# A change to a kernel

A Trainium2 kernel in Tile for eight cores. Each change is traced through the code before it is run; then its result is given, and at the end why.

## The inputs

From the reference program:

~~~python
kernel_name = 'mk_decoder_postln_d1_seqx_r8_e80d7c'
~~~

The reference program's inputs, by name, type and shape, before any split over the cores:

~~~text
x: bfloat16 [8, 256, 128]
ctx_1024: bfloat16 [8, 256, 128]
L0_attn_ln_scale: bfloat16 [128]
L0_attn_ln_bias: bfloat16 [128]
L0_attn_qkv_kernel: bfloat16 [128, 3, 1024]
L0_attn_out_kernel: bfloat16 [1024, 128]
L0_xattn_Wq: bfloat16 [128, 128]
L0_xattn_Wk: bfloat16 [128, 128]
L0_xattn_Wv: bfloat16 [128, 128]
L0_xattn_gru_wih: bfloat16 [384, 128]
L0_xattn_gru_whh: bfloat16 [384, 128]
L0_xattn_gru_bih: bfloat16 [384]
L0_xattn_gru_bhh: bfloat16 [384]
L0_xattn_slot_norm_w: bfloat16 [128]
L0_xattn_input_norm_w: bfloat16 [128]
L0_ffn_w_g: bfloat16 [128, 8]
L0_ffn_c_fc: bfloat16 [8, 128, 512]
L0_ffn_c_proj: bfloat16 [8, 512, 128]
~~~

## The kernel

This version passes the check below.

~~~python
from contextlib import ExitStack
import ml_dtypes
import numpy as np
from concourse import bass, mybir
from concourse.replica_groups import get_cc_xor_peer_info
BF = mybir.dt.bfloat16
F32 = mybir.dt.float32
FR = mybir.dt.float32r
U32 = mybir.dt.uint32
A = mybir.AluOpType
ACT = mybir.ActivationFunctionType
X = mybir.AxisListType.X
SH = ("core_a", "core_b", "hbm")
def input_shard_spec():
    return {"x": (None, SH, None), "ctx_1024": (SH, None, None)}
def _consts():
    q = np.arange(128)
    grp = (q % 32) // 8
    s = q % 8
    k = np.arange(32)
    ml = np.zeros((128, 128), np.float32)
    mr = np.zeros((128, 32), np.float32)
    for b in range(4):
        ml[b] = grp == b
        mr[b] = np.where(k // 8 == b, 0.0, -1e10)
    for a in range(8):
        ml[4 + a] = s == a
        mr[4 + a] = np.where(k % 8 <= a, 0.0, -1e10)
    mr = np.tile(np.repeat(mr, 8, axis=1), (1, 2))
    key = 2 * (q % 64) + q // 64
    strict = (key[:, None] < key[None, :]).astype(np.float32)
    brow = np.zeros((128, 128), np.float32)
    brow[:2] = 1.0
    e = np.zeros((128, 2), np.float32)
    e[0] = np.float32(ml_dtypes.bfloat16(1e-6))
    e[1] = np.float32(1e-6) - e[0]
    return np.concatenate([ml, mr, strict, brow, e], axis=1).astype(ml_dtypes.bfloat16)
def kernel(tc, ins, outs):
    nc = tc.nc
    out = outs[0]
    V, S, G, T = nc.vector, nc.scalar, nc.gpsimd, nc.tensor
    i = {k.replace("L0_", ""): v for k, v in ins.items()}
    ctab = nc.inline_tensor(_consts(), name="ctab")
    with tc.sbuf_pool(name="w", bufs=1) as wp, ExitStack() as es:
        pools = ExitStack()
        es.enter_context(pools)
        pp = pools.enter_context(tc.psum_pool(name="ps", bufs=4))
        pd = pools.enter_context(tc.psum_pool(name="pd", bufs=2))
        def sb(shape, dt, name):
            return wp.tile(shape, dt, name=name)
        def ps(name, dt=F32):
            return pp.tile([128, 512 if dt == F32 else 1024], dt, name=name, tag="ps")
        def ps2(name):
            return pd.tile([128, 2, 512], F32, name=name, tag="pd")
        sched = tc.manual_schedule(engines={mybir.EngineType.PE, mybir.EngineType.Activation, mybir.EngineType.DVE, mybir.EngineType.Pool})
        sched.__enter__()
        ARS, LNEXP, EXP, GELU = "abs_reciprocal_sqrt_and_small", "natural_log_exp_and_others", "exp_and_others", "gelu_and_others"
        S.preload_act_table_set(ARS)
        epst = sb([128, 3], F32, "epst")
        for n, v in enumerate((1e-6, 1e-5, 64e-5)):
            V.memset(epst[:, n:n + 1], v)
        xs = sb([128, 2, 128], BF, "xs")
        nc.sync.dma_start(out=xs[:], in_=i["x"].rearrange("s (p t) d -> (s p) t d", t=2))
        cb = sb([128, 898], BF, "cb")
        idn = sb([128, 128], BF, "idn")
        mL, mR = cb[:, 0:128], cb[:, 128:640]
        strict, brow, epsr = cb[:, 640:768], cb[:, 768:896], cb[:, 896:898]
        lnr = [sb([2, 128], BF, f"lnr{n}") for n in range(2)]
        lnv = sb([128, 4], F32, "lnv")
        def lnload(n, e=G):
            nm = ["attn_ln_scale", "attn_ln_bias", "xattn_slot_norm_w", "xattn_input_norm_w"][n]
            e.dma_start(out=lnr[n // 2][n % 2:n % 2 + 1, :], in_=i[nm].rearrange("(o p) -> o p", o=1))
        lnload(0)
        lnload(1, nc.sync)
        wqkv = sb([128, 3, 1024], BF, "wqkv")
        for n in range(3):
            if n == 2:
                nc.sync.dma_start(out=cb[:], in_=ctab[:, :])
            nc.sync.dma_start(out=wqkv[:, n], in_=i["attn_qkv_kernel"][:, n])
        ctx = sb([128, 2, 128], BF, "ctx")
        nc.sync.dma_start(out=ctx[:], in_=i["ctx_1024"].rearrange("o (p t) d -> (o p) t d", t=2))
        wo = sb([128, 8, 128], BF, "wo")
        nc.sync.dma_start(out=wo[:], in_=i["attn_out_kernel"].rearrange("(t p) d -> p t d", p=128))
        wi = sb([128, 6, 128], BF, "wi")
        nc.sync.dma_start(out=wi[:, 0:3], in_=i["xattn_gru_wih"].rearrange("(t p) d -> p t d", p=128))
        nc.sync.dma_start(out=wi[:, 3:6], in_=i["xattn_gru_whh"].rearrange("(t p) d -> p t d", p=128))
        fc = sb([128, 8, 512], BF, "fc")
        pj = sb([128, 8, 4, 128], BF, "pj")
        def ffn_load(h):
            S.dma_start(out=fc[:, 4 * h:4 * h + 4], in_=i["ffn_c_fc"][4 * h:4 * h + 4].rearrange("e d h -> d e h"))
            S.dma_start(out=pj[:, 4 * h:4 * h + 4].rearrange("p e t d -> p (e t) d"),
                        in_=i["ffn_c_proj"][4 * h:4 * h + 4].rearrange("e (t p) d -> p (e t) d", p=128))
        mhalf = sb([128, 2], F32, "mhalf")
        V.memset(mhalf[:], -0.5)
        V.memset(idn[:], 1.0)
        ones = sb([128, 512], BF, "ones")
        V.memset(ones[:], 1.0)
        brs = sb([1, 384], BF, "brs")
        bh = sb([128, 384], BF, "bh")
        V.memset(bh[:], 0.0)
        stepf = sb([8, 8], BF, "stepf")
        V.memset(stepf[:], 1.0)
        gA = sb([128, 8, 128], BF, "gA")
        gB = sb([64, 8, 256], BF, "gB")
        rhs2 = sb([8, 16], BF, "rhs2")
        V.memset(rhs2[:], 0.0)
        vw = sb([128, 2, 386], BF, "vw")
        V.memset(vw[:, :, 0:2], 1.0)
        pid = nc.vector.partition_id()
        G.affine_select(out=idn[:], in_=idn[:], pattern=[[1, 128]], compare_op=A.is_equal, fill=0.0, base=0, channel_multiplier=-1)
        iot = sb([128, 8], F32, "iot")
        G.iota(iot[:], pattern=[[1, 8]], base=0, channel_multiplier=0, allow_small_or_imprecise_dtypes=True)
        G.affine_select(out=stepf[:], in_=stepf[:], pattern=[[1, 8]], compare_op=A.is_gt, fill=0.0, base=0, channel_multiplier=-1)
        w3 = sb([128, 3, 128], BF, "w3")
        wg = sb([128, 8], BF, "wg")
        class LN:
            def __init__(self, src, name, eps, outt, lnexp=False):
                self.__dict__.update(src=src, name=name, eps=eps, outt=outt, lnexp=lnexp)
            def alloc(self):
                self.st = [sb([128, 6], F32, f"{self.name}st{t}") for t in range(2)]
                self.mv = sb([128, 2, 2], F32, f"{self.name}mv")
                self.ve = sb([128, 2], F32, f"{self.name}ve")
                self.r = sb([128, 2], F32, f"{self.name}r")
            def st1(self, t):
                V.bn_stats(out=self.st[t][:], in_=self.src[:, t])
            def ag(self, t):
                V.bn_aggr(out=self.mv[:, t], in_=self.st[t][:])
            def rstd(self):
                var = self.mv[:, :, 1]
                if self.lnexp:
                    S.activation(self.ve[:], var, ACT.Ln, bias=self.eps)
                    S.activation(self.r[:], self.ve[:], ACT.Exp, scale=-0.5)
                else:
                    S.activation(self.r[:], var, ACT.Abs_reciprocal_sqrt, bias=self.eps)
            def stats2(self):
                self.alloc()
                for f in (self.st1, self.ag):
                    for t in range(2):
                        f(t)
                self.rstd()
            def apply(self, t):
                V.tensor_scalar(self.outt[:, t], self.src[:, t], self.mv[:, t, 0:1], self.r[:, t:t + 1], op0=A.subtract, op1=A.mult)
        L = [ps2(f"L{hf}") for hf in range(2)]
        def heat(n, dst, c=512):
            for _ in range(n):
                T.matmul(dst[:, 0:c], lhsT=ones[:, 0:128], rhs=ones[:, 0:c], start=True, stop=True)
        heat(6, ps("warm"))
        xn = sb([128, 2, 128], BF, "xn")
        plv = ps("plv", BF)
        xT = sb([128, 2, 16, 8], BF, "xT")
        ln = LN(xs, "l0", epst[:, 0:1], xn)
        ln.stats2()
        S.preload_act_table_set(LNEXP)
        T.transpose(plv[:, 0:2], lnr[0][:], idn[0:2, 0:2])
        pv_ = []
        for t in range(2):
            ln.apply(t)
            p = ps(f"pxT{t}", BF)
            T.transpose(p[:, 0:128], xn[:, t], idn[:])
            pv_.append(p[:, 0:128].rearrange("p (s j) -> p j s", s=8))
        V.tensor_copy(lnv[:, 0:2], plv[:, 0:2])
        heat(2, L[0][:, 0])
        V.tensor_scalar(xT[:, 0], pv_[0], lnv[:, 0:1], lnv[:, 1:2], op0=A.mult, op1=A.add)
        S.activation(xT[:, 1], pv_[1], ACT.Identity, scale=lnv[:, 0:1], bias=lnv[:, 1:2])
        idr = sb([128, 128], FR, "idr")
        V.tensor_copy(idr[:], idn[:])
        epsf = sb([128, 2], F32, "epsf")
        V.tensor_copy(epsf[:], epsr)
        lnload(2)
        lnload(3)
        for n, nm in enumerate(["Wq", "Wk", "Wv"]):
            G.dma_start(out=w3[:, n], in_=i["xattn_" + nm][:, :])
        bih, bhh = i["xattn_gru_bih"], i["xattn_gru_bhh"]
        G.dma_start(out=brs[0:1, 0:384], in_=bih.rearrange("(o p) -> o p", o=1))
        G.dma_start(out=bh[0:1, :], in_=bhh.rearrange("(o p) -> o p", o=1))
        G.dma_start(out=wg[:], in_=i["ffn_w_g"][:, :])
        x1 = sb([128, 2, 128], BF, "x1")
        cnt_all = sb([8, 16], BF, "cnt_all")
        cnt = sb([1, 16], BF, "cnt")
        G.memset(gB[:], 0.0)
        before = sb([8, 1], BF, "before")
        cc = es.enter_context(tc.collective(replica_groups=[list(range(8))], shared_outs=[x1[:], cnt_all[:], gA[:], gB[:]], sems=4))
        r1, r2, r3, r4 = cc.sems
        xTf = xT[:].rearrange("p t j s -> p (t j s)")
        qT = sb([128, 8, 256], BF, "qT")
        kTa = sb([128, 8, 256], BF, "kTa")
        va = sb([128, 2, 1024], BF, "va")
        E = sb([128, 2, 2, 32, 8], BF, "E")
        En = sb([128, 2, 2, 32, 8], BF, "En")
        PT = sb([128, 2, 2, 8, 32], BF, "PT")
        nm = sb([128, 2, 2, 8], BF, "nm")
        sm = sb([128, 2, 2, 8], F32, "sm")
        rs = sb([128, 2, 2, 8], BF, "rs")
        def proj1(w, n, eng):
            p = ps("pqk")
            for m in range(2):
                T.matmul(p[:, m * 256:m * 256 + 256], lhsT=wqkv[:, w, (2 * n + m) * 128:(2 * n + m) * 128 + 128], rhs=xTf, start=True, stop=True)
            d = (qT, kTa)[w][:, 2 * n:2 * n + 2].rearrange("p a b -> p (a b)")
            if eng == "a":
                S.copy(d, p[:])
            else:
                V.tensor_copy(d, p[:])
        def linit(hf):
            for par in range(2):
                T.matmul(L[hf][:, par, 0:256], lhsT=mL, rhs=mR[:, 0:256], start=True, stop=False, skip_group_check=True)
        def proj_v(t, n):
            p = ps("pv")
            T.matmul(p[:], lhsT=xTf[:, t * 128:t * 128 + 128], rhs=wqkv[:, 2, n * 512:n * 512 + 512], start=True, stop=True)
            S.copy(va[:, t, n * 512:n * 512 + 512], p[:])
        def logits(hf):
            for h4 in range(4):
                for t in range(2):
                    for gq in range(4):
                        for par in range(2):
                            c = t * 128 + gq * 32
                            o = L[hf][32 * gq:32 * gq + 32, par, 0:256].rearrange("p (k u) -> p u k", u=8)
                            T.matmul(o[:, t * 4 + h4], lhsT=qT[64 * par:64 * par + 64, hf * 4 + h4, c:c + 32],
                                     rhs=kTa[64 * par:64 * par + 64, hf * 4 + h4, c:c + 32], start=False, stop=False,
                                     skip_group_check=True, tile_position=(64 * par, 32 * gq))
        def mx(hf):
            Lh = L[hf][:, :, 0:256]
            V.tensor_reduce(out=nm[:, hf], in_=Lh.rearrange("p a (k u) -> p a u k", u=8), axis=X, op=A.max, negate=True)
        def sub(hf):
            Lh = L[hf][:, :, 0:256]
            for par in range(2):
                T.matmul(Lh[:, par].rearrange("p (k u) -> p k u", u=8), lhsT=idn[:],
                         rhs=nm[:, hf, par].unsqueeze(1).to_broadcast([128, 32, 8]), start=False, stop=True, skip_group_check=True)
        def ex(hf):
            S.activation(E[:, hf].rearrange("p a k u -> p a (k u)"), L[hf][:, :, 0:256], ACT.Exp, scale=0.125)
        def nsum(hf):
            V.tensor_reduce(out=sm[:, hf], in_=E[:, hf].rearrange("p a k u -> p a u k"), axis=X, op=A.add)
        def norm(hf):
            with nc.allow_low_precision(reason="softmax weights are rounded to bf16"):
                V.reciprocal(rs[:, hf], sm[:, hf])
            for par in range(2):
                V.tensor_tensor(En[:, hf, par], E[:, hf, par], rs[:, hf, par].unsqueeze(1).to_broadcast([128, 32, 8]), op=A.mult)
            V.transpose(PT[:, hf].rearrange("p a u q -> p (a u) q"), En[:, hf].rearrange("p a k u -> p a u k"))
        cms = sb([128, 2], F32, "cms")
        cme = sb([128, 2], F32, "cme")
        cjunk = sb([128, 128], BF, "cjunk")
        ctn = sb([128, 2, 128], BF, "ctn")
        cr = sb([128, 2], F32, "cr")
        proj1(0, 0, "a")
        proj1(1, 0, "v")
        proj1(0, 1, "v")
        proj1(1, 1, "a")
        linit(0)
        proj1(0, 2, "a")
        for t in range(2):
            S.activation(cjunk[:], ctx[:, t], ACT.Square, scale=128 ** -0.5, accum_out=cms[:, t:t + 1])
        G.tensor_scalar(cme[:], cms[:], 1e-6, None, op0=A.add)
        G.tensor_tensor(cr[:], cme[:], mhalf[:], op=A.pow)
        for t in range(2):
            G.tensor_scalar(ctn[:, t], ctx[:, t], cr[:, t:t + 1], None, op0=A.mult)
        logits(0)
        mx(0)
        proj1(1, 2, "v")
        proj1(0, 3, "a")
        proj1(1, 3, "v")
        sub(0)
        ex(0)
        linit(1)
        proj_v(0, 0)
        ffn_load(0)
        logits(1)
        nsum(0)
        mx(1)
        proj_v(0, 1)
        proj_v(1, 0)
        sub(1)
        norm(0)
        ex(1)
        proj_v(1, 1)
        ffn_load(1)
        nsum(1)
        norm(1)
        pre = pd.tile([128, 2, 1024], BF, name="pre", tag="pd")
        for n in range(6):
            T.transpose(pre[:, 0, n * 128:n * 128 + 128], wi[:, n], idn[:])
        for t in range(2):
            T.transpose(pre[:, 1, t * 128:t * 128 + 128], ctn[:, t], idn[:])
        T.transpose(pre[:, 1, 256:258], lnr[1][:], idn[0:2, 0:2])
        wT = sb([128, 768], BF, "wT")
        S.copy(wT[:], pre[:, 0, 0:768])
        C = [ps(f"C{gq}") for gq in range(4)]
        cT = sb([128, 2, 2, 4, 8, 16], BF, "cT")
        def av(hf):
            for t in range(2):
                for h4 in range(4):
                    for par in range(2):
                        for gq in range(4):
                            o = ((hf * 2 + t) * 4 + h4) * 32
                            h = 2 * (hf * 4 + h4) + par
                            T.matmul(C[gq][64 * par:64 * par + 64, o:o + 32], lhsT=va[32 * gq:32 * gq + 32, t, h * 64:h * 64 + 64],
                                     rhs=PT[32 * gq:32 * gq + 32, hf, par, t * 4 + h4], start=True, stop=True,
                                     skip_group_check=True, tile_position=(32 * gq, 64 * par))
            for gq in range(4):
                d = cT[:, hf, :, :, :, 4 * gq:4 * gq + 4].rearrange("p t h s j -> p (t h) j s")
                sr = C[gq][:, hf * 256:hf * 256 + 256].rearrange("p (h j s) -> p h j s", h=8, j=4)
                if gq % 2 and hf == 1:
                    V.tensor_copy(d, sr)
                else:
                    S.copy(d, sr)
        av(0)
        pA = pd.tile([128, 2, 512], F32, name="pA", tag="pd")
        heat(1, pA[:, 1])
        T.matmul(pA[:, 0, 0:128], lhsT=w3[:, 1], rhs=w3[:, 0], start=True, stop=True)
        T.matmul(pA[:, 0, 128:512], lhsT=w3[:, 2], rhs=wT[:, 0:384], start=True, stop=True)
        heat(3, pA[:, 1])
        av(1)
        heat(1, pA[:, 1])
        AB = sb([128, 512], BF, "AB")
        S.copy(AB[:], pA[:, 0])
        V.tensor_copy(lnv[:, 2:4], pre[:, 1, 256:258])
        V.tensor_scalar(lnv[:, 2:3], lnv[:, 2:3], float(128 ** -0.5), None, op0=A.mult)
        pnT = sb([128, 256], BF, "pnT")
        S.activation(pnT[:], pre[:, 1, 0:256], ACT.Copy, scale=lnv[:, 3:4])
        y1 = sb([128, 2, 128], F32, "y1")
        x1s = sb([128, 2, 128], BF, "x1s")
        ln = LN(y1, "l1", epst[:, 1:2], x1s, lnexp=True)
        for t in range(2):
            p = ps("po")
            for hf in range(2):
                for h4 in range(4):
                    T.matmul(p[:, 0:128], lhsT=cT[:, hf, t, h4].rearrange("p s j -> p (s j)"), rhs=wo[:, hf * 4 + h4], start=hf + h4 == 0, stop=hf + h4 == 4)
            V.tensor_tensor(y1[:, t], p[:, 0:128], xs[:, t], op=A.add)
        ln.alloc()
        for f in (ln.st1, ln.ag):
            for t in range(2):
                f(t)
        pK = pd.tile([128, 2, 512], F32, name="pK", tag="pd")
        T.matmul(pK[:, 0, 0:256], lhsT=AB[:, 0:128], rhs=pnT[:], start=True, stop=True)
        kT = sb([128, 256], BF, "kT")
        S.activation(kT[:], pK[:, 0, 0:256], ACT.Copy, scale=lnv[:, 2:3])
        ln.rstd()
        S.preload_act_table_set(EXP)
        pvw = pd.tile([128, 2, 512], F32, name="pvw", tag="pd")
        for t in range(2):
            T.matmul(pvw[:, t, 0:384], lhsT=ones[0:1, 0:128], rhs=brs[0:1, 0:384], start=True, stop=False)
            T.matmul(pvw[:, t, 0:384], lhsT=pnT[:, t * 128:t * 128 + 128], rhs=AB[:, 128:512], start=False, stop=True)
        T.matmul(pK[:, 1, 0:384], lhsT=ones[0:1, 0:128], rhs=brs[0:1, 0:384], start=True, stop=True)
        heat(5, ps("hx"))
        ln.apply(0)
        ln.apply(1)
        n1 = cc.remote_dma_broadcast_einops(x1[:].rearrange("p t d -> p (t d)"), x1s[:].rearrange("p t d -> p (t d)"),
                                            remote_sem=r1, rearrange="R (S p) f -> S (R p) f")
        for t in range(2):
            S.copy(vw[:, t, 2:258], pvw[:, t, 0:256])
            S.activation(vw[:, t, 258:386], pvw[:, t, 256:384], ACT.Copy, scale=2.0)
        epsb = sb([128, 386], BF, "epsb")
        V.tensor_copy(epsb[:, 0:2], epsr)
        V.tensor_scalar(epsb[:, 2:258], pK[:, 1, 0:256], epsf[:, 0:1], None, op0=A.mult)
        V.tensor_scalar(epsb[:, 258:386], pK[:, 1, 256:384], epsf[:, 0:1], 2.0, op0=A.mult, op1=A.mult)
        V.tensor_copy(before[:], stepf[:, bass.ds(pid, 1)])
        pools.close()
        pp = pools.enter_context(tc.psum_pool(name="pt", bufs=7))
        wb = pools.enter_context(tc.psum_pool(name="pw", bufs=1))
        warm = wb.tile([128, 512], F32, name="warm2", tag="pw")
        cc.wait_inc(r1, n1, acquire=[x1[:]])
        h = [x1[:, t] for t in range(2)]
        junk = sb([128, 128], BF, "junk")
        y2 = sb([128, 2, 128], F32, "y2")
        x2 = sb([128, 2, 128], BF, "x2")
        ln = LN(y2, "l2", epst[:, 2:3], x2)
        ln.alloc()
        bhs = [bh] + [sb([128, 384], BF, f"bhs{k}") for k in range(2)]
        ms, r, ph = {}, {}, {}
        def rms(it, t):
            if t == 0:
                ms[it] = sb([128, 2], F32, f"ms{it}")
                r[it] = sb([128, 2], FR, f"r{it}")
            V.tensor_tensor_reduce(junk[:], h[t], h[t], 1.0 / 128, 1e-6 * 4 ** it, A.mult, A.add, ms[it][:, t:t + 1])
            G.tensor_tensor(r[it][:, t:t + 1], ms[it][:, t:t + 1], mhalf[:, 0:1], op=A.pow)
        def tr(it, t):
            if t == 0:
                ph[it] = [ps(f"phT{k}", BF) for k in range(2)]
            T.transpose(ph[it][t][:, 0:128], h[t], idn[:])
        for t in range(2):
            rms(0, t)
            tr(0, t)
        x18 = sb([128, 2, 128], F32, "x18")
        for k in range(2):
            G.tensor_tensor(bhs[k + 1][:], bhs[k][:], bhs[k][:], op=A.add)
        for it in range(3):
            n_ = f"i{it}"
            hT = sb([128, 256], BF, n_ + "hT")
            psc = [ps(f"psc{mt}") for mt in range(2)]
            for t in range(2):
                S.copy(hT[:, t * 128:t * 128 + 128], ph[it][t][:, 0:128])
                for mt in range(2):
                    T.matmul(psc[mt][:, t * 128:t * 128 + 128], lhsT=kT[:, mt * 128:mt * 128 + 128], rhs=hT[:, t * 128:t * 128 + 128], start=True, stop=True, skip_group_check=True)
                if t == 0:
                    heat(1, warm, 256)
            sc = sb([128, 512], F32, n_ + "sc")
            for mt in range(2):
                S.copy(sc[:, mt * 256:mt * 256 + 256], psc[mt][:, 0:256])
            prb = ps("prb")
            gh = sb([128, 2, 384], F32, n_ + "gh")
            pgh = [ps(f"pgh{t}") for t in range(2)]
            def ghm(t, a):
                if a == 0:
                    T.matmul(pgh[t][:, 0:384], lhsT=brow, rhs=bhs[it][:], start=True, stop=False, skip_group_check=True)
                else:
                    T.matmul(pgh[t][:, 0:384], lhsT=hT[:, t * 128:t * 128 + 128], rhs=wT[:, 384:768], start=False, stop=True, skip_group_check=True)
            ghm(0, 0)
            for t in range(2):
                T.matmul(prb[:, t * 128:t * 128 + 128], lhsT=r[it][:, t:t + 1].to_broadcast([128, 128]), rhs=idr[:], start=True, stop=True)
            ghm(0, 1)
            ghm(1, 0)
            ghm(1, 1)
            Em = sb([128, 2, 256], BF, n_ + "Em")
            zm = sb([128, 2], F32, n_ + "zm")
            rz = sb([128, 2], F32, n_ + "rz")
            Ep = sb([128, 2, 256], BF, n_ + "Ep")
            pg = [ps(f"pg{t}") for t in range(2)]
            for mt in range(2):
                mxt = sb([128, 2], F32, f"{n_}mx{mt}")
                ss = psc[mt][:, 0:256]
                V.tensor_tensor_reduce(ss, sc[:, mt * 256:mt * 256 + 256], prb[:, 0:256], 1.0, -3.0e38, A.mult, A.max, mxt[:, 0:1])
                V.tensor_scalar(mxt[:, 1:2], mxt[:, 0:1], -1.0, None, op0=A.mult)
                S.activation(Em[:, mt], ss, ACT.Exp, bias=mxt[:, 1:2], accum_out=zm[:, mt:mt + 1])
            for t in range(2):
                S.activation(gh[:, t], pgh[t][:, 0:384], ACT.Copy, scale=0.5 ** it)
            for mt in range(2):
                V.reciprocal(rz[:, mt:mt + 1], zm[:, mt:mt + 1])
                V.tensor_scalar(Ep[:, mt], Em[:, mt], rz[:, mt:mt + 1], None, op0=A.mult)
            for t in range(2):
                T.matmul(pg[t][:, 2:386], lhsT=brow, rhs=epsb[:, 2:386], start=True, stop=False, skip_group_check=True)
            heat(1, warm)
            for t in range(2):
                T.matmul(prb[:, 256 + t:257 + t], lhsT=brow, rhs=epsb[:, 0:1], start=t == 0, stop=False, skip_group_check=True)
            for mt in range(2):
                for t in range(2):
                    T.matmul(prb[:, 256 + t:257 + t], lhsT=Ep[:, mt, t * 128:t * 128 + 128], rhs=vw[:, mt, 0:1], start=False, stop=mt == 1, skip_group_check=True)
                for t in range(2):
                    T.matmul(pg[t][:, 2:386], lhsT=Ep[:, mt, t * 128:t * 128 + 128], rhs=vw[:, mt, 2:386], start=False, stop=mt == 1, skip_group_check=True)
            heat(8, warm)
            hn_ = [sb([128, 128], BF, f"{n_}h{t}") for t in range(2)]
            def two(c, dt, nm):
                return [sb([128, c], dt, f"{n_}{nm}{t}") for t in range(2)]
            tz, P, nn, om, nw, tzh = two(256, BF, "tz"), two(128, F32, "P"), two(128, BF, "nn"), two(128, BF, "om"), two(128, BF, "nw"), two(128, BF, "tzh")
            zh = two(128, BF if it < 2 else F32, "zh")
            de2 = sb([128, 2], F32, n_ + "de")
            de = [de2[:, t:t + 1] for t in range(2)]
            k2 = 2.0 ** it
            base = h
            if it == 2:
                S.activation(x18[:], x1[:], ACT.Copy, scale=8.0)
                for t in range(2):
                    G.tensor_tensor(x18[:, t], x18[:, t], h[t], op=A.add)
                base = [x18[:, t] for t in range(2)]
            V.reciprocal(de2[:], prb[:, 256:258])
            for t in range(2):
                V.scalar_tensor_tensor(pg[t][:, 2:258], pg[t][:, 2:258], de[t], gh[:, t, 0:256], op0=A.mult, op1=A.add)
                S.activation(tz[t][:], pg[t][:, 2:258], ACT.Tanh, scale=0.5)
                G.tensor_tensor(tzh[t][:], tz[t][:, 128:256], h[t], op=A.mult)
                G.tensor_tensor(zh[t][:], tzh[t][:], base[t], op=A.add)
            for t in range(2):
                V.scalar_tensor_tensor(P[t][:], tz[t][:, 0:128], 1.0, gh[:, t, 256:384], op0=A.add, op1=A.mult)
                V.tensor_scalar(om[t][:], tz[t][:, 128:256], -k2, k2, op0=A.mult, op1=A.add)
                V.scalar_tensor_tensor(pg[t][:, 258:386], pg[t][:, 258:386], de[t], P[t][:], op0=A.mult, op1=A.add)
                S.activation(nn[t][:], pg[t][:, 258:386], ACT.Tanh, scale=0.5)
            if it < 2:
                h = [hn_[t][:] for t in range(2)]
                V.tensor_tensor(nw[0][:], nn[0][:], om[0][:], op=A.mult)
                V.tensor_tensor(hn_[0][:], nw[0][:], zh[0][:], op=A.add)
                V.tensor_tensor(nw[1][:], nn[1][:], om[1][:], op=A.mult)
                tr(it + 1, 0)
                heat(1, warm, 256)
                rms(it + 1, 0)
                V.tensor_tensor(hn_[1][:], nw[1][:], zh[1][:], op=A.add)
                tr(it + 1, 1)
                rms(it + 1, 1)
            else:
                for t in range(2):
                    V.tensor_tensor(nw[t][:], nn[t][:], om[t][:], op=A.mult)
                    V.tensor_tensor(y2[:, t], nw[t][:], zh[t][:], op=A.add)
                    if t:
                        ln.ag(0)
                    else:
                        ln.st1(0)
                ln.st1(1)
                ln.ag(1)
                S.preload_act_table_set(ARS)
                ln.rstd()
                S.preload_act_table_set(GELU)
                for _ in range(5):
                    T.matmul(warm[:], lhsT=nw[1][:], rhs=ones[:], start=True, stop=True)
        for t in range(2):
            ln.apply(t)
        pools.close()
        pd_ = pools.enter_context(tc.psum_pool(name="pdn", bufs=4))
        pu_ = pools.enter_context(tc.psum_pool(name="pup", bufs=4))
        def psd(name, dt=F32):
            return pd_.tile([128, 512 if dt == F32 else 1024], dt, name=name, tag="pd")
        def psu(name):
            return pu_.tile([128, 512], F32, name=name, tag="pu")
        x2T = sb([128, 2, 2, 64], BF, "x2T")
        px = []
        for t in range(2):
            p = pu_.tile([128, 1024], BF, name=f"px2{t}", tag="pu")
            T.transpose(p[:, 0:128], x2[:, t], idn[:])
            V.tensor_copy(x2T[:, :, t], p[:, 0:128].rearrange("d (h p) -> d h p", h=2))
        xm = sb([128, 2, 128], BF, "xm")
        for H in range(2):
            for t in range(2):
                nc.sync.dma_start(out=xm[t * 64:t * 64 + 64, H], in_=x2[H * 64:H * 64 + 64, t])
        xh = [x2T[:, H].rearrange("d t p -> d (t p)") for H in range(2)]
        pgt = psd("pgt")
        for H in range(2):
            T.matmul(pgt[:, H * 8:H * 8 + 8], lhsT=xh[H], rhs=wg[:], start=True, stop=True)
        units = [(e, H) for H in range(2) for e in range(8)]
        hTs, pos = {}, {}
        def up(k):
            e, H = units[k]
            hT = hTs[k] = sb([128, 4, 128], BF, f"hT{k}")
            p = psu("pfc")
            for m in range(4):
                T.matmul(p[:, m * 128:m * 128 + 128], lhsT=fc[:, e, m * 128:m * 128 + 128], rhs=xh[H], start=True, stop=True)
            S.activation(hT[:].rearrange("p a b -> p (a b)"), p[:], ACT.Gelu)
        def down(k):
            e, H = units[k]
            if k % 2 == 0:
                pos[k] = psd("ppj")
            po = pos[k] = pos[k - k % 2]
            o = po[:, (k % 2) * 128:(k % 2) * 128 + 128]
            for q in range(4):
                T.matmul(o, lhsT=hTs[k][:, q], rhs=pj[:, e, q], start=q == 0, stop=q == 3, skip_group_check=True)
        lg = sb([128, 2, 8], F32, "lg")
        V.tensor_copy(lg[:].rearrange("p t e -> p (t e)"), pgt[:, 0:16])
        msk = sb([128, 2, 16], BF, "msk")
        pr = sb([128, 2, 2], F32, "pr")
        top = sb([128, 2, 8], F32, "top")
        ix = sb([128, 2, 8], U32, "ix")
        ixf = sb([128, 2, 2], F32, "ixf")
        df = sb([128, 2, 2], F32, "df")
        for t in range(2):
            V.max(out=top[:, t], in_=lg[:, t])
        for t in range(2):
            V.max_index(out=ix[:, t], in_max=top[:, t], in_values=lg[:, t])
        V.tensor_tensor(df[:, :, 0], top[:, :, 0], top[:, :, 1], op=A.subtract)
        V.tensor_copy(ixf[:], ix[:, :, 0:2])
        for t in range(2):
            for c in range(2):
                V.tensor_scalar(msk[:, t, c * 8:c * 8 + 8], iot[:], ixf[:, t, c:c + 1], None, op0=A.is_equal)
        up(0)
        up(1)
        S.activation(df[:, :, 1], df[:, :, 0], ACT.Tanh, scale=0.5)
        up(2)
        up(3)
        down(0)
        for t in range(2):
            T.matmul(pgt[0:1, 16:32], lhsT=ones[:, 0:1], rhs=msk[:, t], start=t == 0, stop=t == 1)
        up(4)
        down(1)
        V.tensor_copy(cnt[:], pgt[0:1, 16:32])
        n2 = cc.remote_dma_broadcast_einops(cnt_all[:], cnt[:], remote_sem=r2, repeat="R p f -> S (R p) f")
        V.tensor_scalar(pr[:, :, 0], df[:, :, 1], 0.5, 0.5, op0=A.mult, op1=A.add)
        V.tensor_scalar(pr[:, :, 1], df[:, :, 1], -0.5, 0.5, op0=A.mult, op1=A.add)
        up(5)
        down(2)
        up(6)
        cc.wait_inc(r2, n2, acquire=[cnt_all[:]])
        V.tensor_copy(rhs2[:, 8:16], cnt_all[:, 0:8])
        wts = sb([128, 2, 8], F32, "wts")
        for H in range(2):
            o = pgt[:, 32 + H * 16:48 + H * 16]
            if H == 1:
                T.matmul(o, lhsT=ones[:, 0:128], rhs=msk[:, 0], start=True, stop=False, skip_group_check=True)
            T.matmul(o, lhsT=strict, rhs=msk[:, H], start=H == 0, stop=False, skip_group_check=True)
            T.matmul(o, lhsT=before[:, 0:1].to_broadcast([8, 128]), rhs=cnt_all[:], start=False, stop=False, skip_group_check=True)
            T.matmul(o, lhsT=ones[0:8, 0:128], rhs=rhs2[:], start=False, stop=True, skip_group_check=True)
        down(3)
        up(7)
        down(4)
        up(8)
        down(5)
        keep = sb([128, 2, 16], BF, "keep")
        kw = sb([128, 2, 8], F32, "kw")
        for t in range(2):
            V.scalar_tensor_tensor(keep[:, t], pgt[:, 32 + t * 16:48 + t * 16], 640.0, msk[:, t], op0=A.is_lt, op1=A.mult)
        for t in range(2):
            V.tensor_scalar(kw[:, t], keep[:, t, 0:8], pr[:, t, 0:1], None, op0=A.mult)
        for t in range(2):
            V.scalar_tensor_tensor(wts[:, t], keep[:, t, 8:16], pr[:, t, 1:2], kw[:, t], op0=A.mult, op1=A.add)
        y = sb([128, 2, 128], BF, "y")
        na = [sb([128, 2, 128], F32, f"acc{e}") for e in range(8)]
        def add(k):
            e, H = units[k]
            o = pos[k][:, (k % 2) * 128:(k % 2) * 128 + 128]
            w = wts[:, H, e:e + 1]
            if k == 1:
                V.tensor_scalar(na[1][:, 0], o, w, None, op0=A.mult)
                return
            prev = na[e - (2 if H == 0 else 1)][:, H] if e else xm[:, H]
            V.scalar_tensor_tensor(na[e][:, H], o, w, prev, op0=A.mult, op1=A.add)
        yl = sb([128, 2, 128], F32, "yl")
        ln = LN(yl, "l3", epst[:, 1:2], y)
        ln.alloc()
        def rstd0():
            V.tensor_scalar_add(ln.ve[:, 0:1], ln.mv[:, 0, 1:2], 1e-5)
            G.tensor_tensor(ln.r[:, 0:1], ln.ve[:, 0:1], mhalf[:, 0:1], op=A.pow)
        def last():
            e, H = units[15]
            V.scalar_tensor_tensor(yl[:, 1], pos[15][:, 128:256], wts[:, 1, 7:8], na[6][:, 1], op0=A.mult, op1=A.add)
        for k in range(6, 16):
            if k + 3 < 16:
                up(k + 3)
            if k == 15:
                S.preload_act_table_set(ARS)
            down(k)
            if k == 7:
                for j in range(8):
                    add(j)
                V.tensor_tensor(yl[:, 0], na[6][:, 0], na[7][:, 0], op=A.add)
            elif k == 9:
                add(8)
                ln.st1(0)
                add(9)
                ln.ag(0)
            elif k == 11:
                add(10)
                rstd0()
                add(11)
            elif k == 13:
                ln.apply(0)
                n4 = cc.remote_dma_broadcast_einops(gA[:], y[:, 0], remote_sem=r4, repeat="R p f -> S p R f")
                add(12)
                add(13)
        add(14)
        last()
        ln.st1(1)
        ln.ag(1)
        S.activation(ln.r[:, 1:2], ln.mv[:, 1, 1:2], ACT.Abs_reciprocal_sqrt, bias=ln.eps)
        ln.apply(1)
        cc.wait_inc(r4, n4, acquire=[gA[:]])
        for t in range(2):
            nc.sync.dma_start(out=out[:, 0:128].rearrange("b (p t) d -> t p b d", t=2)[t], in_=gA[t * 64:t * 64 + 64])
        sched.__exit__(None, None, None)
        for arm in tc.SwitchCoreId([mybir.EngineType.Pool], n=128):
            me_ = arm.logical % 8
            if me_ == 0:
                tot = 2 * sum(bin(get_cc_xor_peer_info(arm.logical + k, k).peer_dma_mask).count("1") for k in range(1, 8))
                cc.wait_inc(r3, tot, acquire=[gB[:]])
            else:
                pi = get_cc_xor_peer_info(arm.logical, me_)
                for t in range(2):
                    cc.remote_dma(gB[:, me_, t * 128:t * 128 + 128], y[t * 64:t * 64 + 64, 1], remote_sem=r3, pid=pi.peer_pid,
                                  routing_id=pi.peer_routing_id, dma_engine_mask=pi.peer_dma_mask)
        es.close()
        outB = out[:, 128:256].rearrange("b (p t) d -> p b t d", t=2)
        for t in range(2):
            S.dma_start(out=outB[:, 0, t], in_=y[t * 64:t * 64 + 64, 1])
        nc.sync.dma_start(out=outB[:, 1:8].rearrange("p b t d -> p b (t d)"), in_=gB[:, 1:8])
~~~

## The check

Each version is built for the chip and then run in the instruction-level simulator with its race detector on. The run must end, and the outputs must be finite and agree with the reference within bounds. A version can fail by a data race, a semaphore race, a deadlock, NaN or inf, wrong values, a read of memory that it has not written, or a refusal by the build. The simulator fills memory that was never written with NaN and refuses most reads of bytes that still belong to an earlier tile. Tile gives a tile its slot at its first write; tiles of one tag take their slots in the order in which the code first writes them, while other ready work may be reordered; a deadlock over slots is found when the kernel is built.

## Change 1, to the kernel above

~~~diff
--- before.py
+++ after.py
@@ -520,10 +520,11 @@
             S.activation(hT[:].rearrange("p a b -> p (a b)"), p[:], ACT.Gelu)
         def down(k):
             e, H = units[k]
-            if k % 2 == 0:
+            c = k % 2 if k < 8 else 0
+            if c == 0:
                 pos[k] = psd("ppj")
-            po = pos[k] = pos[k - k % 2]
-            o = po[:, (k % 2) * 128:(k % 2) * 128 + 128]
+            pos[k] = po = pos[k - c]
+            o = po[:, c * 128:c * 128 + 128]
             for q in range(4):
                 T.matmul(o, lhsT=hTs[k][:, q], rhs=pj[:, e, q], start=q == 0, stop=q == 3, skip_group_check=True)
         lg = sb([128, 2, 8], F32, "lg")
@@ -587,7 +588,8 @@
         na = [sb([128, 2, 128], F32, f"acc{e}") for e in range(8)]
         def add(k):
             e, H = units[k]
-            o = pos[k][:, (k % 2) * 128:(k % 2) * 128 + 128]
+            c = k % 2 if k < 8 else 0
+            o = pos[k][:, c * 128:c * 128 + 128]
             w = wts[:, H, e:e + 1]
             if k == 1:
                 V.tensor_scalar(na[1][:, 0], o, w, None, op0=A.mult)
@@ -602,7 +604,7 @@
             G.tensor_tensor(ln.r[:, 0:1], ln.ve[:, 0:1], mhalf[:, 0:1], op=A.pow)
         def last():
             e, H = units[15]
-            V.scalar_tensor_tensor(yl[:, 1], pos[15][:, 128:256], wts[:, 1, 7:8], na[6][:, 1], op0=A.mult, op1=A.add)
+            V.scalar_tensor_tensor(yl[:, 1], pos[15][:, 0:128], wts[:, 1, 7:8], na[6][:, 1], op0=A.mult, op1=A.add)
         for k in range(6, 16):
             if k + 3 < 16:
                 up(k + 3)
@@ -613,21 +615,19 @@
                 for j in range(8):
                     add(j)
                 V.tensor_tensor(yl[:, 0], na[6][:, 0], na[7][:, 0], op=A.add)
+                ln.st1(0)
+                ln.ag(0)
+                rstd0()
+            elif k == 8:
+                add(8)
             elif k == 9:
-                add(8)
-                ln.st1(0)
                 add(9)
-                ln.ag(0)
-            elif k == 11:
+            elif k == 10:
                 add(10)
-                rstd0()
-                add(11)
-            elif k == 13:
                 ln.apply(0)
                 n4 = cc.remote_dma_broadcast_einops(gA[:], y[:, 0], remote_sem=r4, repeat="R p f -> S p R f")
-                add(12)
-                add(13)
-        add(14)
+            elif k < 15:
+                add(k)
         last()
         ln.st1(1)
         ln.ag(1)
~~~

### Trace

1. The diff, hunk by hunk.
- `down(k)`: the column half becomes `c = k % 2 if k < 8 else 0`. Units 0 to 7 still share PSUM tiles in pairs; units 8 to 15 each take their own `psd("ppj")` tile (pool `pdn`, tag `pd`, four slots).
- `add(k)`: the same `c` picks the columns read from `pos[k]`.
- `last()`: reads `pos[15][:, 0:128]` instead of `128:256`.
- Loop over `k` from 6 to 15: the half-0 layer norm moves to `k == 7`, `ln.apply(0)` and the broadcast `n4` (semaphore `r4`, buffer `gA`) move from 13 to 10, and the adds get the arms `k == 8`, `9`, `10` and `elif k < 15: add(k)`. The separate `add(14)` after the loop goes.

2. Columns. For k=0, c=0: a new tile is made, and `pos[k] = po = pos[k - c]` stores it again. For k=1, c=1: `pos[1] = pos[0]`, columns 128:256. For k=7, c=1: `pos[6]`, columns 128:256. For k=8, c=0: a new tile, columns 0:128. For k=15, c=0: a new tile, columns 0:128, which `last()` now reads. Writer and readers use the same formula, so no stale column is read from PSUM.

3. Accumulation bits. In a pair, the odd unit's `start=q == 0` clears the whole bank's has_written bits, but the even unit has finished its four matmuls by then, and the Trainium skill's PSUM page says the clear touches bits and not data. From k=8 on there is one group to a tile, so nothing interferes there.

4. Do eight more tiles deadlock on four slots? First writes come in the order pgt, t0, t2, t4, t6, t8, t9, t10, t11, t12, t13, t14, t15.
- t6 (k=6) needs pgt's slot: its last readers are the `keep` instructions, issued before the loop.
- t8 needs t0: `add(0)` and `add(1)`, issued in the k=7 arm.
- t9 needs t2 and t10 needs t4: adds 2 to 5, in the same arm.
- t11 needs t6: adds 6 and 7, in the same arm.
- t12 needs t8: `add(8)` at k=8.
- t15 needs t11: `add(11)` at k=11.
Each release comes from a Vector instruction written before the `down` that needs it, and that Vector instruction depends only on earlier matmuls. No slot cycle forms.

5. The moved layer norm. At k=7, `yl[:, 0]` is written from `na[6][:, 0]` and `na[7][:, 0]`, then `ln.st1(0)`, `ln.ag(0)`, `rstd0()`. The statistics tiles come from `ln.alloc()`, before the loop. `rstd0` writes `ln.ve[:, 0:1]` on Vector, and GpSimd raises it into `ln.r[:, 0:1]`. At k=10 `ln.apply(0)` reads that column; Tile tracks the cross-engine edge. Column 1 of `r` is written later by `S.activation(ln.r[:, 1:2], ...)`. Operands are unchanged and all in SBUF.

6. The moved broadcast. `n4` reads `y[:, 0]`, written by `ln.apply(0)` just above it, and `cc.wait_inc(r4, n4, acquire=[gA[:]])` stays after the loop. `r4` has no other increment, and apart from `shared_outs` the printed kernel has no other use of `gA` before that wait. Nothing here opens a second way to meet the wait.

7. Now the adds, arm by arm. Does each unit get added exactly once, and in order?
- k=15: no arm matches, since 15 < 15 is false; `last()` handles unit 15.
- k=14: `elif k < 15` gives `add(14)`, e=6, H=1, prev `na[5][:, 1]`, written by `add(13)`.
- k=11: `add(11)`, e=3, H=1, prev `na[2][:, 1]`, written by `add(10)`.
- k=8: `add(8)`, e=0, prev `xm[:, 1]`, loaded by DMA.
- k=7: adds 0 to 7.
- k=6: the tests `k == 7`, `8`, `9`, `10` all fail, and `6 < 15` is true. So `add(6)` is emitted on the first trip. Previously k=6 matched no arm.

8. What `add(6)` reads at k=6. `units[6]` is (6, 0), so e=6, H=0. The product operand is `pos[6][:, 0:128]`, just written by `down(6)`; `wts[:, 0, 6:7]` was written before the loop. The third operand is `na[e - (2 if H == 0 else 1)][:, H]`, that is `na[4][:, 0]`.

9. Who writes `na[4][:, 0]` before that? `na` is a list of new tiles `acc0` to `acc7`, with no memset. Column 0 of `acc4` is written only by `add(4)`, which is emitted in the `k == 7` arm, one trip later. Its column 1 is written by `add(12)`, later still. Could the scheduler place `add(4)` first? DVE is in the `manual_schedule` engine set, and the read precedes the write in the code, so the tracker sees at most a write-after-read edge from `add(6)` to `add(4)`. Nothing closes this: the read meets a tile that has had no write at all, and not even a slot given by one.

10. Consequence for the values. At k=7 `add(6)` runs again after `add(4)` and overwrites `na[6][:, 0]` with the proper sum before `yl[:, 0]` reads it. The final numbers would therefore be finite and right; the fault is the read itself, which yields the NaN fill if it gets as far as execution. The duplicate is on one in-order Vector stream with tracked dependencies, so it adds no race.

11. Weighing. Slots, columns, layer-norm order and the broadcast hold. The stray `add(6)` on the first trip reads column 0 of `acc4` before that column's only writer, on every schedule and every core. The forecast is a failure by a read of memory never written; a report as NaN on the way, or an objection at build time to the unwritten tile, is the lesser alternative.

Verdict before the run: it reads memory that it has not written, or goes out of bounds (chance of passing: 3 in 100).

### Result

The version read memory that it had not written, or went out of bounds.

~~~text
concourse.bass_interp.WorkerFailure: Worker process crashed during simulation: 1 (exit code 1), 3 (exit code 1), 4 (exit code 1), 5 (exit code 1), 6 (exit code 1), 7 (exit code 1), 8 (exit code 1)
Worker 1 raised RuntimeError: Attempt to read data for sbuf tensor acc4_1198 (id: 188) accessed memory that's uninitialized
(The other workers' errors are in this exception's `raised`, and on stderr.)
~~~

## Trying a fix

Steps 7 to 9 found this fault: the message's `acc4_1198` is `na[4]`, whose column 0 the stray `add(6)` reads at k=6. The catch-all `elif k < 15:` set it off. A repair can keep k=6 out of that arm while leaving units 11 to 14 in it.

~~~diff
--- before.py
+++ after.py
@@ -627,5 +627,5 @@
                 ln.apply(0)
                 n4 = cc.remote_dma_broadcast_einops(gA[:], y[:, 0], remote_sem=r4, repeat="R p f -> S p R f")
-            elif k < 15:
+            elif 10 < k < 15:
                 add(k)
         last()
~~~

With the lower bound, k=6 matches no arm; units 0 to 7 are added at k=7, units 8 to 14 once each in their own trips, and unit 15 in `last()`. Every `prev` is then written before it is read. The patch adds no tile or wait. The remaining risk is a second fault in the four-slot tile order or in the earlier `n4` send that the crash hid; the recounted releases and the single use of `r4` make that unlikely. Chance of passing: 94 in 100.

The patched version passed the check.

The run confirms that bounding the last arm is enough for the check; the patched version was not run on a chip. The patch cures the fault: it removes the early instruction, adds no wait and gives up nothing of the one-tile-per-unit layout or the earlier broadcast. An explicit empty arm for k = 6 would serve as well. The forecast's worry about slots and the earlier send did not come true.

## Why change 1 failed

The deciding rule is the check's: a Vector instruction's read of SBUF memory that nothing has written is refused, even when its result is later overwritten. Before the change, the arms named 7, 9, 11 and 13 alone, so the first trip added nothing and every accumulator was written before its reader.

By the code, a chip's output would not be harmed: the early call's result is rewritten in the next trip before `yl[:, 0]` is formed from it. Only the checker objects.

The trace in hindsight. Steps 7 to 9 decided it: the arms run by hand, the stray call on the first trip, and the search for a writer of its operand.

In step 4 the "eight more tiles" are a miscount. Units 8 to 15 take eight tiles where pairs took four, so four more; the listed thirteen first writes are right. Step 4 also says that each releasing Vector instruction "depends only on earlier matmuls": the adds also read `wts` and, but for `add(1)`, either `xm` or an earlier accumulator. None of these waits for the `down` that needs the slot, so no cycle follows.

Step 10's account of the final values holds against the code for a run that gets past the read. Its remark that the read yields the NaN fill once it is executed did not hold: the simulator reached the read, refused it and stopped there.

The result settles the doubt in step 11 over how the fault would be reported: it is the simulator's refusal of the read, and the build let it through. The patched version keeps the new slot order, the moved layer norm and the early broadcast, and its pass agrees with the conclusions of steps 2 to 6, though no run tested them one by one.

To carry over. When an explicit list of loop arms is folded into a catch-all such as `elif k < 15`, run by hand every trip that formerly matched no arm, the first and the last included: it may now call the body before the operands of that call are written.
